# A change to a kernel

A Trainium2 kernel in raw Bass. Each change is traced through the code before it is run; then its result is given, and at the end why.

## The inputs

From the reference program:

~~~python
kernel_name = 'mk_gnn_resnorm_d1_gnn_r8_7c8440'
~~~

The reference program's inputs, by name, type and shape:

~~~text
x: float32 [6250, 128]
src: int32 [200000]
dst: int32 [200000]
edge_attr_256: float32 [200000, 256]
L0_gnn_W1_w: float32 [128, 256]
L0_gnn_W1_b: float32 [128]
L0_gnn_W2_w: float32 [128, 128]
L0_gnn_W2_b: float32 [128]
L0_gnn_W3_w: float32 [128, 128]
L0_gnn_W3_b: float32 [128]
L0_gnn_ln1_g: float32 [128]
L0_gnn_ln1_b: float32 [128]
L0_gnn_d1_w: float32 [512, 128]
L0_gnn_d1_b: float32 [512]
L0_gnn_d2_w: float32 [128, 512]
L0_gnn_d2_b: float32 [128]
L0_gnn_ln2_g: float32 [128]
L0_gnn_ln2_b: float32 [128]
~~~

## The kernel

This version passes the check below.

~~~python
from contextlib import ExitStack
import concourse.bass as bass
from concourse import mybir
ALU = mybir.AluOpType
ACT = mybir.ActivationFunctionType
F32 = mybir.dt.float32
F32R = mybir.dt.float32r
BF16 = mybir.dt.bfloat16
I32 = mybir.dt.int32
P = 128
H = 128
K_IN = 256
KC = K_IN // P
FF = 512
FC = FF // P
NODES = 6250
EDGES = 200000
SCALE = 30.0
EPS = 1e-5
TPB = 4
BLOCK = TPB * P
UNROLL = 4
BLOCKS = -(-EDGES // BLOCK)
TILES = -(-EDGES // P)
PADDED_EDGES = BLOCKS * BLOCK
GROUPS = -(-NODES // (TPB * P))
CPP = GROUPS * TPB
PADDED_NODES = P * CPP
TRASH = PADDED_NODES
ZERO_ROWS = 27
RPP = -(-(CPP + 1) // ZERO_ROWS) * ZERO_ROWS
ROWS = P * RPP
DIV_SHIFT = 14
DIV_MUL = -(-(1 << DIV_SHIFT) // (CPP // 4))
assert CPP % 4 == 0 and all((n // 4 * DIV_MUL) >> DIV_SHIFT == n // CPP for n in range(PADDED_NODES))
assert PADDED_NODES // 4 * DIV_MUL < 1 << 24
FIRST_IDS = 8
TABLES = TPB
WHOLE = 2
PIECE_ROWS = 9
PIECES_AFTER = {2: 2, 3: 2, 4: 2, 5: 2, 6: 2, 7: 2}
FIRST_TABLES = (0, 1) * 4 + (0, 1, 2) * 4 + (0, 1, 2, 3)
NORM3 = 1
NORM2 = 2
PROJECT = 2
FEED = 3
HN = 4
NORM1 = 5
LAYER3 = 6
TURN = 7
TABLES_AHEAD = 8
NORM_LEADS = (NORM1, NORM2, NORM3)
WEIGHT_COLS = {"w1": KC * H, "b1": 1, "w2": H, "w3": H, "d1": FF, "d1b": FC, "d2": FC * H}
ROW_NAMES = ("b3", "g1", "be1", "d2b", "g2", "be2")
class Step:
    def __init__(self, base, n, unroll):
        self.base, self.n, self.unroll = base, n, unroll
        self.slot = n % unroll
    def ahead(self, k):
        return Step(self.base, self.n + k, self.unroll)
    def number(self):
        return self.n if self.base is None else self.base * self.unroll + self.n
    def exists(self, count):
        return self.base is not None or 0 <= self.n < count
def steps(eng, count, unroll, lead, whole=None):
    turns = ((count if whole is None else whole) - lead) // unroll
    loop = turns > 2
    for n in range(-lead, unroll if loop else count):
        yield Step(None, n, unroll)
    if loop:
        with eng.Fori(1, turns) as turn:
            for slot in range(unroll):
                yield Step(turn, slot, unroll)
        for n in range(turns * unroll, count):
            yield Step(None, n, unroll)
def after(eng, sems, step, inc=1, upto=None):
    back = inc - (inc if upto is None else upto)
    if step.base is None:
        if step.n >= 0:
            eng.wait_ge(sems[step.slot], (step.n // step.unroll + 1) * inc - back)
    else:
        assert (step.n // step.unroll + 2) * inc > back
        eng.wait_ge(sems[step.slot], step.base * inc + ((step.n // step.unroll + 1) * inc - back))
def apart(eng):
    eng.nop(nofuse=True)
def build(nc, edges_t, src_cols, x, weights, rows, b2_in, out):
    with ExitStack() as ctx:
        def sb(name, shape, dt=F32):
            return ctx.enter_context(nc.sbuf_tensor(name, shape, dt))
        def ps(name, shape):
            return ctx.enter_context(nc.psum_tensor(name, shape, F32))
        def sem(name):
            return ctx.enter_context(nc.semaphore(name))
        def sems(name, n):
            return [sem(f"{name}{k}") for k in range(n)]
        tables = [nc.dram_tensor(f"node_sums{t}", (ROWS, H), F32, kind="Internal").ap() for t in range(TABLES)]
        rows_ps = ps("rows_ps", [P, TPB, P])
        h1_ps = [ps(f"h1_ps{k}", [P, BLOCK]) for k in range(2)]
        h2_ps = [ps(f"h2_ps{k}", [P, TPB, H]) for k in range(2)]
        sum_ps = [ps(f"sum_ps{k}", [P, TPB, H]) for k in range(2)]
        count_ps = ps("count_ps", [P, CPP])
        ident = sb("ident", [P, P])
        not_before = sb("not_before", [P, P])
        iota_i = sb("iota_i", [P, P], I32)
        iota = sb("iota", [P, P], BF16)
        trash_i = sb("trash_i", [P, 1], I32)
        trash = sb("trash", [P, 1])
        ones3 = sb("ones3", [3, P], BF16)
        zero_h = sb("zero_h", [P, P], BF16)
        x_sb = sb("x_sb", [P, CPP, H])
        zeros = x_sb[:, 0:ZERO_ROWS, :]
        weights_sb = sb("weights_sb", [P, sum(WEIGHT_COLS.values())])
        at, part = 0, {}
        for name, width in WEIGHT_COLS.items():
            part[name] = weights_sb[:, at:at + width]
            at += width
        w1_sb = part["w1"].rearrange("p (k f) -> p k f", k=KC)
        w2_sb, w3_sb, d1_sb, b1_sb, d1b_sb = (part[name] for name in ("w2", "w3", "d1", "b1", "d1b"))
        d2_sb = part["d2"].rearrange("p (c f) -> p c f", c=FC)
        b2_row = sb("b2_row", [3, H])
        b2_rest = sb("b2_rest", [3, 2, H])
        b2_part = sb("b2_part", [3, 3, H], BF16)
        b2_sum = sb("b2_sum", [3, 2, H])
        b2_split = sb("b2_split", [3, H], BF16)
        bcast = sb("bcast", [P, len(ROW_NAMES), H])
        B3, G1, BE1, D2B, G2, BE2 = (bcast[:, k, :] for k in range(len(ROW_NAMES)))
        be1_d2b = sb("be1_d2b", [P, H])
        src_sb = sb("src_sb", [P, BLOCKS, TPB], I32)
        ids = sb("ids", [P, BLOCKS, 3, TPB])
        edge_in = [sb(f"edge_in{k}", [P, KC, BLOCK]) for k in range(UNROLL)]
        ids_now = [sb(f"ids_now{k}", [P, 3, TPB]) for k in range(UNROLL)]
        same = [sb(f"same{k}", [P, TPB, P], F32R) for k in range(UNROLL)]
        rank = [sb(f"rank{k}", [P, TPB]) for k in range(UNROLL)]
        dest_f = [sb(f"dest_f{k}", [P, TPB]) for k in range(UNROLL)]
        dest = [sb(f"dest{k}", [P, TPB], I32) for k in range(UNROLL)]
        hot_p = [sb(f"hot_p{k}", [P, TPB, P], BF16) for k in range(UNROLL)]
        hot_c = [sb(f"hot_c{k}", [P, TPB, CPP], BF16) for k in range(UNROLL)]
        h1 = [sb(f"h1_{k}", [P, BLOCK]) for k in range(2)]
        h2_hi = [sb(f"h2_hi{k}", [P, TPB, H], F32R) for k in range(2)]
        h2_lo = [sb(f"h2_lo{k}", [P, TPB, H], F32R) for k in range(2)]
        sums = [sb(f"sums{k}", [P, TPB, H]) for k in range(UNROLL)]
        tab_in = [sb(f"tab_in{k}", [P, TABLES, TPB, H]) for k in range(2)]
        pair_sum = sb("pair_sum", [P, TABLES // 2, TPB, H])
        agg, hn, hn_t = sums[0:2], sums[2:4], h1
        agg_t = [sb(f"agg_t{k}", [P, BLOCK]) for k in range(2)]
        count_sb = sb("count_sb", [P, CPP])
        xb = sb("xb", [P, CPP, H])
        dh_x = sb("dh_x", [P, TPB, H])
        count_now = sb("count_now", [P, TPB])
        y = [[sb(f"y{k}_{q}", [P, TPB, H]) for q in range(2)] for k in range(3)]
        scaled1 = [sb(f"scaled1_{k}", [P, TPB, H]) for k in range(2)]
        scaled2 = sb("scaled2", [P, TPB, H])
        hb = [sb(f"hb{k}", [P, TPB, H]) for k in range(2)]
        hid = [[edge_in[2 * k + c // KC][:, c % KC, :] for c in range(FC)] for k in range(2)]
        normed = [[sb(f"normed{k}_{q}", [P, TPB, H]) for q in range(2)] for k in range(3)]
        stats = [sb(f"stats{k}", [P, TPB, 6]) for k in range(3)]
        mean_var = [sb(f"mean_var{k}", [P, 3, TPB, 2]) for k in range(2)]
        std = [sb(f"std{k}", [P, 3, TPB]) for k in range(2)]
        rstd = [sb(f"rstd{k}", [P, 3, TPB]) for k in range(2)]
        shift = [sb(f"shift{k}", [P, 3, TPB]) for k in range(2)]
        eps = sb("eps", [P, 1])
        weights_in = sem("weights_in")
        rows_in = sem("rows_in")
        src_in = sems("src_in", 2)
        consts_made = sem("consts_made")
        dve_step = sem("dve_step")
        zeros_made = sem("zeros_made")
        eps_made = sem("eps_made")
        pool_step = sem("pool_step")
        tables_zeroed = sems("tables_zeroed", TABLES)
        pe_const = sem("pe_const")
        edges_in = sems("edges_in", UNROLL)
        ids_ready = sems("ids_ready", UNROLL)
        rows_ready = sems("rows_ready", UNROLL)
        h1_done = sems("h1_done", UNROLL)
        h1_ready = sems("h1_ready", UNROLL)
        h2_done = sems("h2_done", UNROLL)
        h2_hi_ready = sems("h2_hi_ready", UNROLL)
        h2_ready = sems("h2_ready", UNROLL)
        rank_made = sems("rank_made", UNROLL)
        dest_f_made = sems("dest_f_made", UNROLL)
        rows_chosen = sems("rows_chosen", UNROLL)
        sum_done = sems("sum_done", UNROLL)
        sums_ready = sems("sums_ready", UNROLL)
        scattered = [sems(f"scattered{t}_", UNROLL) for t in range(TPB)]
        edges_done = sem("edges_done")
        counts_done = sem("counts_done")
        counts_ready = sem("counts_ready")
        x_all_in = sem("x_all_in")
        tables_in = sems("tables_in", 2)
        pairs_added = sems("pairs_added", 2)
        agg_ready = sems("agg_ready", 2)
        agg_turned = sems("agg_turned", 2)
        agg_t_ready = sems("agg_t_ready", 2)
        dh_done = sems("dh_done", 2)
        dh_x_made = sems("dh_x_made", 2)
        y_made = [sems(f"y{k}_made", 2) for k in range(3)]
        stats_made = [sems(f"stats_made{k}_", 2) for k in range(3)]
        var_ready = [sems(f"var_ready{k}_", 2) for k in range(3)]
        std_ready = sems("std_ready", 2)
        rstd_made = sems("rstd_made", 2)
        shift_ready = sems("shift_ready", 2)
        normed_ready = [sems(f"normed_ready{k}_", 2) for k in range(3)]
        scaled1_made = sems("scaled1_made", 2)
        scaled2_made = sems("scaled2_made", 2)
        hn_ready = sems("hn_ready", 2)
        hb_ready = sems("hb_ready", 2)
        xb_ready = sem("xb_ready")
        row_made = sem("row_made")
        hn_turned = sems("hn_turned", 2)
        hn_t_ready = sems("hn_t_ready", 2)
        hid_done = sems("hid_done", 2)
        hid_ready = sems("hid_ready", 2)
        ff_done = sems("ff_done", 2)
        stored = sems("stored", 2)
        WEIGHTS = 2
        ZERO_DMAS = [RPP // (ZERO_ROWS if t < WHOLE else PIECE_ROWS) for t in range(TABLES)]
        X_GROUPS = 2
        X_DMAS = -(-GROUPS // X_GROUPS)
        PE_CONSTS = 3
        block = ctx.enter_context(nc.Block())
        @block.sync
        def _(sp):
            sp.dma_start(src_sb[:, 0:FIRST_IDS], src_cols[:, 0:FIRST_IDS]).then_inc(src_in[0], 16)
            sp.dma_start(weights_sb[:], weights).then_inc(weights_in, 16)
            sp.dma_start(b2_row[:], b2_in.to_broadcast([3, H])).then_inc(weights_in, 16)
            def load(s):
                after(sp, h1_done, s.ahead(-UNROLL))
                sp.dma_start(edge_in[s.slot][:], edges_t[s.number()]).then_inc(edges_in[s.slot], 16)
            def zero(t, first, count):
                sp.dma_start(tables[t].rearrange("(p r) f -> p r f", p=P)[:, first:first + count],
                             zeros[:, 0:count]).then_inc(tables_zeroed[t], 16)
            pieces = [(t, first) for t in range(WHOLE, TABLES) for first in range(0, RPP, PIECE_ROWS)]
            def load_first(n):
                load(Step(None, n, UNROLL))
                for t, first in [pieces.pop(0) for _ in range(PIECES_AFTER.get(n, 0))]:
                    zero(t, first, PIECE_ROWS)
            load_first(0)
            load_first(1)
            sp.wait_ge(zeros_made, 2)
            for t in range(WHOLE):
                for first in range(0, RPP, ZERO_ROWS):
                    zero(t, first, ZERO_ROWS)
            for n in range(2, UNROLL):
                load_first(n)
            sp.dma_start(src_sb[:, FIRST_IDS:], src_cols[:, FIRST_IDS:]).then_inc(src_in[1], 16)
            sp.dma_start(bcast[:], rows.to_broadcast([P, len(ROW_NAMES) * H]).rearrange(
                "p (k f) -> p k f", f=H)).then_inc(rows_in, 16)
            def load_x(first, count):
                first, end = first * TPB, min(first + count, GROUPS) * TPB
                sp.dma_start(x_sb[:, first:end, :], x.rearrange("(p c) f -> p c f", p=P)[:, first:end]
                             ).then_inc(x_all_in, 16)
            groups_of_x = 0
            for s in steps(sp, BLOCKS, UNROLL, UNROLL, TILES // TPB):
                if s.ahead(UNROLL).exists(BLOCKS):
                    if s.base is not None:
                        load(s.ahead(UNROLL))
                    elif s.n >= 0:
                        load_first(s.n + UNROLL)
                if s.base is None and s.n > BLOCKS - 2 * UNROLL:
                    if groups_of_x == 0:
                        for t in range(TABLES):
                            sp.wait_ge(tables_zeroed[t], 16 * ZERO_DMAS[t])
                    after(sp, h1_done, s)
                    load_x(groups_of_x, X_GROUPS)
                    groups_of_x += X_GROUPS
            while groups_of_x < X_DMAS * X_GROUPS:
                load_x(groups_of_x, X_GROUPS)
                groups_of_x += X_GROUPS
            def nodes(ap, g):
                return ap.rearrange("(p g c) f -> g p c f", g=GROUPS, c=TPB)[g]
            def load_tables(s):
                after(sp, agg_ready, s.ahead(-2))
                for t in range(TABLES):
                    sp.dma_start(tab_in[s.slot][:, t], nodes(tables[t][0:PADDED_NODES], s.number())
                                 ).then_inc(tables_in[s.slot], 16)
            def store(s):
                after(sp, normed_ready[2], s)
                sp.dma_start(nodes(out, s.number()), normed[2][s.slot][:]).then_inc(stored[s.slot], 16)
            sp.wait_ge(edges_done, 1)
            for s in steps(sp, GROUPS, 2, TABLES_AHEAD + 1):
                if s.ahead(TABLES_AHEAD + 1).exists(GROUPS):
                    load_tables(s.ahead(TABLES_AHEAD + 1))
                if s.exists(GROUPS):
                    store(s)
            for q in range(2):
                sp.wait_ge(stored[q], 16 * ((GROUPS + 1 - q) // 2))
        @block.gpsimd
        def _(pool):
            nc.gpsimd.memset(zeros[:, ZERO_ROWS // 2:], 0.0).then_inc(zeros_made, 1)
            nc.gpsimd.memset(ident[:], 0.0).then_inc(pool_step, 1)
            nc.gpsimd.memset(not_before[:], 1.0).then_inc(pool_step, 1)
            pool.wait_ge(pool_step, 2)
            nc.gpsimd.affine_select(out=ident[:], in_=ident[:], compare_op=ALU.not_equal, fill=1.0, base=0,
                                    pattern=[[-1, P]], channel_multiplier=1).then_inc(consts_made, 1)
            nc.gpsimd.affine_select(out=not_before[:], in_=not_before[:], compare_op=ALU.is_ge, fill=0.0, base=0,
                                    pattern=[[-1, P]], channel_multiplier=1).then_inc(consts_made, 1)
            nc.gpsimd.iota(iota_i[:], [[1, P]], base=0, channel_multiplier=0).then_inc(consts_made, 1)
            nc.gpsimd.iota(trash_i[:], [[0, 1]], base=TRASH, channel_multiplier=1).then_inc(consts_made, 1)
            def table_of(tile):
                return FIRST_TABLES[tile] if tile < len(FIRST_TABLES) else tile % TPB
            def wait_for_table(tile):
                before = [i for i in range(tile) if table_of(i) == table_of(tile)]
                if before:
                    after(pool, scattered[before[-1] % TPB], Step(None, before[-1] // TPB, UNROLL), 16)
                else:
                    pool.wait_ge(tables_zeroed[table_of(tile)], 16 * ZERO_DMAS[table_of(tile)])
            def scatter(s):
                after(pool, sums_ready, s)
                after(pool, rows_chosen, s)
                for t in range(TPB if s.base is not None else min(TPB, TILES - s.n * TPB)):
                    if s.base is None:
                        wait_for_table(s.n * TPB + t)
                    else:
                        after(pool, scattered[t], s.ahead(-1), 16)
                    table = tables[t if s.base is not None else table_of(s.n * TPB + t)]
                    apart(pool)
                    pool.indirect_dma_start(
                        table, bass.IndirectOffsetOnAxis(ap=dest[s.slot][:, t:t + 1], axis=0),
                        sums[s.slot][:, t, :], None, compute_op=ALU.add).then_inc(scattered[t][s.slot], 16)
            assert len(FIRST_TABLES) <= (2 * UNROLL - 1) * TPB
            for s in steps(pool, BLOCKS, UNROLL, UNROLL, TILES // TPB):
                if s.ahead(UNROLL).exists(BLOCKS):
                    scatter(s.ahead(UNROLL))
            for t in range(TPB):
                for k in range(UNROLL):
                    pool.wait_ge(scattered[t][k], 16 * len(range(k * TPB + t, TILES, UNROLL * TPB)))
            pool.sem_inc(edges_done, 1)
            def add_tables(s):
                q = s.slot
                after(pool, tables_in, s, 16 * TABLES)
                after(pool, agg_turned, s.ahead(-2))
                after(pool, agg_ready, s.ahead(-1))
                for k in range(TABLES // 2):
                    nc.gpsimd.tensor_tensor(pair_sum[:, k], tab_in[q][:, 2 * k], tab_in[q][:, 2 * k + 1],
                                            ALU.add).then_inc(pairs_added[q], 1)
                after(pool, pairs_added, s, TABLES // 2)
                nc.gpsimd.tensor_tensor(agg[q][:], pair_sum[:, 0], pair_sum[:, 1], ALU.add).then_inc(agg_ready[q], 1)
            def add_d2b(s):
                after(pool, scaled1_made, s)
                after(pool, y_made[1], s.ahead(-2))
                nc.gpsimd.tensor_tensor(hb[s.slot][:], scaled1[s.slot][:], be1_d2b[:].unsqueeze(1).to_broadcast([P, TPB, H]),
                                        ALU.add).then_inc(hb_ready[s.slot], 1)
            def third_input(s):
                q = s.slot
                after(pool, normed_ready[1], s)
                after(pool, y_made[2], s.ahead(-1))
                nc.gpsimd.tensor_tensor(scaled2[:], normed[1][q][:], G2.unsqueeze(1).to_broadcast([P, TPB, H]),
                                        ALU.mult).then_inc(scaled2_made[q], 1)
                after(pool, scaled2_made, s)
                after(pool, normed_ready[2], s.ahead(-2))
                apart(pool)
                nc.gpsimd.tensor_tensor(y[2][q][:], scaled2[:], xb[:, bass.ds(s.number() * TPB, TPB), :],
                                        ALU.add).then_inc(y_made[2][q], 1)
            pool.wait_ge(row_made, 1)
            pool.wait_ge(xb_ready, 1)
            for s in steps(pool, GROUPS, 2, TABLES_AHEAD):
                if s.ahead(NORM3).exists(GROUPS):
                    third_input(s.ahead(NORM3))
                if s.ahead(HN).exists(GROUPS):
                    add_d2b(s.ahead(HN))
                if s.ahead(TABLES_AHEAD).exists(GROUPS):
                    add_tables(s.ahead(TABLES_AHEAD))
        @block.scalar
        def _(act):
            def relu1(s):
                after(act, h1_done, s)
                after(act, h2_done, s.ahead(-2))
                nc.scalar.activation(h1[s.slot % 2][:], h1_ps[s.slot % 2][:], ACT.Relu,
                                     bias=b1_sb[:, 0:1]).then_inc(h1_ready[s.slot], 1)
            def relu2(s):
                after(act, h2_done, s)
                after(act, sum_done, s.ahead(-2))
                nc.scalar.activation(h2_hi[s.slot % 2][:], h2_ps[s.slot % 2][:], ACT.Relu).then_inc(h2_hi_ready[s.slot], 1)
            def take_sums(s):
                after(act, sum_done, s)
                for t in range(TPB):
                    after(act, scattered[t], s.ahead(-UNROLL), 16)
                nc.scalar.copy(sums[s.slot][:], sum_ps[s.slot % 2][:]).then_inc(sums_ready[s.slot], 1)
            act.wait_ge(weights_in, 16 * WEIGHTS)
            for s in steps(act, BLOCKS, UNROLL, 2, TILES // TPB):
                if s.ahead(2).exists(BLOCKS):
                    relu1(s.ahead(2))
                if s.ahead(1).exists(BLOCKS):
                    relu2(s.ahead(1))
                if s.exists(BLOCKS):
                    take_sums(s)
            act.wait_ge(counts_done, 1)
            nc.scalar.mul(count_sb[:], count_ps[:], 1.0 / SCALE).then_inc(counts_ready, 1)
            def take_agg(s):
                after(act, agg_turned, s)
                after(act, dh_done, s.ahead(-2))
                nc.scalar.copy(agg_t[s.slot][:], rows_ps[:].rearrange("p t n -> p (t n)")).then_inc(agg_t_ready[s.slot], 1)
            def take_hn(s):
                after(act, hn_turned, s)
                after(act, hid_done, s.ahead(-2), FC)
                nc.scalar.copy(hn_t[s.slot][:], sum_ps[0][:].rearrange("p t n -> p (t n)")).then_inc(hn_t_ready[s.slot], 1)
            def take_hidden(s, c):
                after(act, hid_done, s, FC, c + 1)
                after(act, ff_done, s.ahead(-2))
                nc.scalar.activation(hid[s.slot][c], h1_ps[c % 2][:], ACT.Relu,
                                     bias=d1b_sb[:, c:c + 1]).then_inc(hid_ready[s.slot], 1)
            def root(step, norms):
                for k, s in norms:
                    after(act, var_ready[k], s)
                q = step.slot
                after(act, rstd_made, step.ahead(-2))
                nc.scalar.activation(std[q][:], mean_var[q][:, :, :, 1], ACT.Sqrt, bias=eps[:, 0:1]
                                     ).then_inc(std_ready[q], 1)
            def normalize(step, k, s):
                q = step.slot
                after(act, shift_ready, step)
                after(act, [scaled1_made, scaled2_made][k] if k < 2 else stored, s.ahead(-2), 1 if k < 2 else 16)
                for t in range(TPB):
                    op = nc.scalar.activation(normed[k][s.slot][:, t, :], y[k][s.slot][:, t, :], ACT.Identity,
                                              bias=shift[q][:, k, t:t + 1], scale=rstd[q][:, k, t:t + 1])
                op.then_inc(normed_ready[k][s.slot], 1)
            act.wait_ge(eps_made, 3)
            def normalize_all(s, of=range(3)):
                for k in of:
                    if s.ahead(NORM_LEADS[k] - 1).exists(GROUPS):
                        normalize(s.ahead(NORM1 - 1), k, s.ahead(NORM_LEADS[k] - 1))
            for s in steps(act, GROUPS, 2, TURN):
                feeds = s.ahead(FEED).exists(GROUPS)
                if feeds:
                    take_hn(s.ahead(FEED))
                for k in range(3):
                    normalize_all(s, [k])
                    if feeds:
                        take_hidden(s.ahead(FEED), k)
                if feeds:
                    take_hidden(s.ahead(FEED), 3)
                if s.ahead(TURN).exists(GROUPS):
                    take_agg(s.ahead(TURN))
                norms = [(k, s.ahead(lead)) for k, lead in enumerate(NORM_LEADS) if s.ahead(lead).exists(GROUPS)]
                if norms:
                    root(s.ahead(NORM1), norms)
        @block.tensor
        def _(pe):
            pe.wait_ge(consts_made, 4)
            pe.wait_ge(weights_in, 16 * WEIGHTS)
            pe.wait_ge(pe_const, PE_CONSTS)
            nc.tensor.matmul(count_ps[:], zero_h[:], zero_h[:, 0:CPP], start=True, stop=False)
            def spread_ids(s):
                after(pe, ids_ready, s)
                after(pe, rank_made, s.ahead(-1))
                for t in range(TPB):
                    mm = nc.tensor.transpose(rows_ps[:, t, :], ids_now[s.slot][:, 0, t:t + 1].to_broadcast([P, P]), ident[:])
                mm.then_inc(rows_ready[s.slot], 1)
            def layer1(s):
                after(pe, edges_in, s, 16)
                after(pe, h1_ready, s.ahead(-2))
                for k in range(KC):
                    mm = nc.tensor.matmul(h1_ps[s.slot % 2][:], w1_sb[:, k, :], edge_in[s.slot][:, k, :],
                                          start=(k == 0), stop=(k == KC - 1))
                mm.then_inc(h1_done[s.slot], 1)
            def layer2(s):
                after(pe, h1_ready, s)
                after(pe, h2_ready, s.ahead(-2))
                h2o = h2_ps[s.slot % 2]
                nc.tensor.matmul(h2o[:], ones3[:], b2_split[:].unsqueeze(1).to_broadcast([3, TPB, H]),
                                 start=True, stop=False)
                for t in range(TPB):
                    mm = nc.tensor.matmul(h2o[:, t, :], h1[s.slot % 2][:, t * P:(t + 1) * P], w2_sb[:],
                                          start=False, stop=(t == TPB - 1))
                mm.then_inc(h2_done[s.slot], 1)
            def sum_same(s):
                after(pe, rank_made, s)
                after(pe, h2_ready, s)
                after(pe, sums_ready, s.ahead(-2))
                for t in range(TPB):
                    for part in (h2_hi, h2_lo):
                        nc.tensor.matmul(sum_ps[s.slot % 2][:, t, :], same[s.slot][:, t, :], part[s.slot % 2][:, t, :],
                                         start=(part is h2_hi), stop=(part is h2_lo))
                after(pe, rows_chosen, s)
                for t in range(TPB):
                    mm = nc.tensor.matmul(count_ps[:], hot_p[s.slot][:, t, :], hot_c[s.slot][:, t, :],
                                          start=False, stop=False)
                mm.then_inc(sum_done[s.slot], 1)
            for s in steps(pe, BLOCKS, UNROLL, 2, TILES // TPB):
                if s.ahead(2).exists(BLOCKS):
                    spread_ids(s.ahead(2))
                    layer1(s.ahead(2))
                if s.ahead(1).exists(BLOCKS):
                    layer2(s.ahead(1))
                if s.exists(BLOCKS):
                    sum_same(s)
            nc.tensor.matmul(count_ps[:], zero_h[:], zero_h[:, 0:CPP], start=False, stop=True).then_inc(counts_done, 1)
            last = Step(None, BLOCKS - 1, UNROLL)
            after(pe, rank_made, last)
            after(pe, h2_ready, last)
            after(pe, sums_ready, last)
            after(pe, sums_ready, last.ahead(-1))
            def turn_agg(s):
                after(pe, agg_ready, s)
                after(pe, agg_t_ready, s.ahead(-1))
                for t in range(TPB):
                    mm = nc.tensor.transpose(rows_ps[:, t, :], agg[s.slot][:, t, :], ident[:])
                mm.then_inc(agg_turned[s.slot], 1)
            def layer3(s):
                after(pe, agg_t_ready, s)
                after(pe, dh_x_made, s.ahead(-1))
                for t in range(TPB):
                    mm = nc.tensor.matmul(h2_ps[0][:, t, :], agg_t[s.slot][:, t * P:(t + 1) * P], w3_sb[:],
                                          start=True, stop=True)
                mm.then_inc(dh_done[s.slot], 1)
            def turn_hn(s):
                after(pe, hn_ready, s)
                after(pe, hn_t_ready, s.ahead(-1))
                for t in range(TPB):
                    mm = nc.tensor.transpose(sum_ps[0][:, t, :], hn[s.slot][:, t, :], ident[:])
                mm.then_inc(hn_turned[s.slot], 1)
            def hidden(s, c):
                if c == 0:
                    after(pe, hn_t_ready, s)
                if c < 2:
                    after(pe, hid_ready, s.ahead(-1), FC, c + 3)
                else:
                    after(pe, hid_ready, s, FC, c - 1)
                nc.tensor.matmul(h1_ps[c % 2][:], d1_sb[:, c * P:(c + 1) * P], hn_t[s.slot][:],
                                 start=True, stop=True).then_inc(hid_done[s.slot], 1)
            def project(s, t):
                if t == 0:
                    after(pe, y_made[1], s.ahead(-1))
                    after(pe, hid_ready, s, FC)
                for c in range(FC):
                    mm = nc.tensor.matmul(h2_ps[1][:, t, :], hid[s.slot][c][:, t * P:(t + 1) * P], d2_sb[:, c, :],
                                          start=(c == 0), stop=(c == FC - 1))
                if t == TPB - 1:
                    mm.then_inc(ff_done[s.slot], 1)
            for s in steps(pe, GROUPS, 2, TURN):
                if s.ahead(FEED).exists(GROUPS):
                    turn_hn(s.ahead(FEED))
                for k in range(TPB):
                    if s.ahead(FEED).exists(GROUPS):
                        hidden(s.ahead(FEED), k)
                    if s.ahead(PROJECT).exists(GROUPS):
                        project(s.ahead(PROJECT), k)
                if s.ahead(LAYER3).exists(GROUPS):
                    layer3(s.ahead(LAYER3))
                if s.ahead(TURN).exists(GROUPS):
                    turn_agg(s.ahead(TURN))
        @block.vector
        def _(dve):
            half = ZERO_ROWS // 2
            nc.vector.memset(zeros[:, 0:half], 0.0).then_inc(zeros_made, 1)
            nc.vector.memset(eps[:], EPS).then_inc(eps_made, 1)
            for q in range(2):
                nc.vector.memset(mean_var[q][:], 1.0).then_inc(eps_made, 1)
            nc.vector.memset(zero_h[:], 0.0).then_inc(pe_const, 1)
            nc.vector.memset(ones3[:], 1.0).then_inc(pe_const, 1)
            done = [0]
            def then(instruction):
                done[0] += 1
                instruction.then_inc(dve_step, 1)
                dve.wait_ge(dve_step, done[0])
            def work_out_ids(a, b):
                node, part, col = (ids[:, a:b, k, :] for k in range(3))
                div = src_sb[:, a:b]
                then(nc.vector.tensor_copy(node, div))
                then(nc.vector.tensor_scalar(div, div, 2, None, ALU.logical_shift_right))
                then(nc.vector.tensor_scalar(div, div, DIV_MUL, None, ALU.mult))
                then(nc.vector.tensor_scalar(div, div, DIV_SHIFT, None, ALU.logical_shift_right))
                then(nc.vector.tensor_copy(part, div))
                then(nc.vector.scalar_tensor_tensor(out=col, in0=part, scalar=-float(CPP), in1=node,
                                                    op0=ALU.mult, op1=ALU.add))
            dve.wait_ge(src_in[0], 16)
            work_out_ids(0, FIRST_IDS)
            dve.wait_ge(consts_made, 4)
            then(nc.vector.tensor_copy(iota[:], iota_i[:]))
            then(nc.vector.tensor_copy(trash[:], trash_i[:]))
            dve.wait_ge(weights_in, 16 * WEIGHTS)
            then(nc.vector.tensor_copy(b2_part[:, 0], b2_row[:]))
            then(nc.vector.tensor_tensor(b2_rest[:, 0], b2_row[:], b2_part[:, 0], ALU.subtract))
            then(nc.vector.tensor_copy(b2_part[:, 1], b2_rest[:, 0]))
            then(nc.vector.tensor_tensor(b2_rest[:, 1], b2_rest[:, 0], b2_part[:, 1], ALU.subtract))
            then(nc.vector.tensor_copy(b2_part[:, 2], b2_rest[:, 1]))
            then(nc.vector.tensor_scalar(b2_sum[:, 0], b2_part[:, 0], ident[0:3, 0:1], None, ALU.mult))
            then(nc.vector.scalar_tensor_tensor(out=b2_sum[:, 1], in0=b2_part[:, 1], scalar=ident[0:3, 1:2],
                                                in1=b2_sum[:, 0], op0=ALU.mult, op1=ALU.add))
            nc.vector.scalar_tensor_tensor(out=b2_split[:], in0=b2_part[:, 2], scalar=ident[0:3, 2:3],
                                           in1=b2_sum[:, 1], op0=ALU.mult, op1=ALU.add).then_inc(pe_const, 1)
            def take_ids(s):
                after(dve, rows_ready, s.ahead(-UNROLL))
                after(dve, rows_chosen, s.ahead(-UNROLL))
                nc.vector.tensor_copy(ids_now[s.slot][:], ids[:, s.number()]).then_inc(ids_ready[s.slot], 1)
            def compare(s):
                k = s.slot
                after(dve, rows_ready, s)
                after(dve, ids_ready, s)
                after(dve, sum_done, s.ahead(-UNROLL))
                for t in range(TPB):
                    op = nc.vector.scalar_tensor_tensor(
                        out=same[k][:, t, :], in0=rows_ps[:, t, :], scalar=ids_now[k][:, 0, t:t + 1],
                        in1=not_before[:], op0=ALU.is_equal, op1=ALU.mult, accum_out=rank[k][:, t:t + 1])
                op.then_inc(rank_made[k], 1)
            def choose_rows(s):
                k = s.slot
                for t in range(TPB):
                    after(dve, scattered[t], s.ahead(-UNROLL), 16)
                after(dve, rank_made, s)
                nc.vector.tensor_scalar(dest_f[k][:], rank[k][:], 1.5, trash[:, 0:1],
                                        ALU.is_gt, ALU.mult).then_inc(dest_f_made[k], 1)
                after(dve, dest_f_made, s)
                nc.vector.tensor_tensor(dest[k][:], dest_f[k][:], ids_now[k][:, 0, :], ALU.max).then_inc(rows_chosen[k], 1)
            def one_hot(s):
                k = s.slot
                for t in range(TPB):
                    nc.vector.tensor_scalar(hot_p[k][:, t, :], iota[:], ids_now[k][:, 1, t:t + 1], None, ALU.is_equal)
                    nc.vector.tensor_scalar(hot_c[k][:, t, :], iota[:, 0:CPP], ids_now[k][:, 2, t:t + 1],
                                                 None, ALU.is_equal)
            def low_part(s):
                after(dve, h2_hi_ready, s)
                after(dve, sum_done, s.ahead(-2))
                nc.vector.scalar_tensor_tensor(out=h2_lo[s.slot % 2][:], in0=h2_ps[s.slot % 2][:], scalar=0.0,
                                               in1=h2_hi[s.slot % 2][:].bitcast(F32), op0=ALU.max,
                                               op1=ALU.subtract).then_inc(h2_ready[s.slot], 1)
            for s in steps(dve, BLOCKS, UNROLL, 3, TILES // TPB):
                if s.ahead(3).exists(BLOCKS):
                    take_ids(s.ahead(3))
                if s.ahead(2).exists(BLOCKS):
                    compare(s.ahead(2))
                if s.base is None and s.n == UNROLL - 1:
                    dve.wait_ge(src_in[1], 16)
                    work_out_ids(FIRST_IDS, BLOCKS)
                    dve.wait_ge(rows_in, 16)
                    nc.vector.tensor_tensor(be1_d2b[:], BE1, D2B, ALU.add).then_inc(row_made, 1)
                if s.ahead(1).exists(BLOCKS):
                    low_part(s.ahead(1))
                if s.ahead(2).exists(BLOCKS):
                    one_hot(s.ahead(2))
                    choose_rows(s.ahead(2))
            dve.wait_ge(x_all_in, 16 * X_DMAS)
            nc.vector.tensor_tensor(xb[:], x_sb[:], BE2.unsqueeze(1).to_broadcast([P, CPP, H]), ALU.add).then_inc(xb_ready, 1)
            def row_over(ap):
                return ap.unsqueeze(1).to_broadcast([P, TPB, H])
            def statistics(k, s):
                after(dve, y_made[k], s)
                after(dve, var_ready[k], s.ahead(-1))
                for t in range(TPB):
                    op = nc.vector.bn_stats(stats[k][:, t, :], y[k][s.slot][:, t, :])
                op.then_inc(stats_made[k][s.slot], 1)
            def variance(step, k, s):
                q = step.slot
                after(dve, stats_made[k], s)
                after(dve, shift_ready, step.ahead(-2))
                apart(dve)
                for t in range(TPB):
                    op = nc.vector.bn_aggr(mean_var[q][:, k, t, :], stats[k][:, t, :])
                op.then_inc(var_ready[k][s.slot], 1)
            def first_input(s):
                q, c = s.slot, s.number() * TPB
                after(dve, dh_done, s)
                after(dve, y_made[0], s.ahead(-1))
                nc.vector.tensor_copy(count_now[:], count_sb[:, bass.ds(c, TPB)])
                nc.vector.scalar_tensor_tensor(out=dh_x[:], in0=h2_ps[0][:], scalar=1.0 / SCALE,
                                               in1=x_sb[:, bass.ds(c, TPB), :], op0=ALU.mult,
                                               op1=ALU.add).then_inc(dh_x_made[q], 1)
                after(dve, dh_x_made, s)
                after(dve, normed_ready[0], s.ahead(-2))
                for t in range(TPB):
                    op = nc.vector.scalar_tensor_tensor(out=y[0][q][:, t, :], in0=B3, scalar=count_now[:, t:t + 1],
                                                        in1=dh_x[:, t, :], op0=ALU.mult, op1=ALU.add)
                op.then_inc(y_made[0][q], 1)
            def scale_first(s):
                after(dve, normed_ready[0], s)
                after(dve, hn_ready, s.ahead(-2))
                after(dve, hb_ready, s.ahead(-2))
                nc.vector.tensor_tensor(scaled1[s.slot][:], normed[0][s.slot][:], row_over(G1),
                                        ALU.mult).then_inc(scaled1_made[s.slot], 1)
            def shift_first(s):
                after(dve, scaled1_made, s)
                after(dve, hn_turned, s.ahead(-2))
                nc.vector.tensor_tensor(hn[s.slot][:], scaled1[s.slot][:], row_over(BE1),
                                        ALU.add).then_inc(hn_ready[s.slot], 1)
            def second_input(s):
                q = s.slot
                after(dve, ff_done, s)
                after(dve, hb_ready, s)
                after(dve, normed_ready[1], s.ahead(-2))
                nc.vector.tensor_tensor(y[1][q][:], h2_ps[1][:], hb[q][:], ALU.add).then_inc(y_made[1][q], 1)
            def reciprocals(step, s):
                q = step.slot
                after(dve, std_ready, step)
                for k, lead in enumerate(NORM_LEADS):
                    if s.ahead(lead - 2).exists(GROUPS):
                        after(dve, normed_ready[k], s.ahead(lead - 2))
                nc.vector.reciprocal(rstd[q][:], std[q][:]).then_inc(rstd_made[q], 1)
                after(dve, rstd_made, step)
                nc.vector.scalar_tensor_tensor(out=shift[q][:], in0=mean_var[q][:, :, :, 0], scalar=-1.0, in1=rstd[q][:],
                                               op0=ALU.mult, op1=ALU.mult).then_inc(shift_ready[q], 1)
            dve.wait_ge(counts_ready, 1)
            for s in steps(dve, GROUPS, 2, NORM1):
                step = s.ahead(NORM1)
                first, second, third, scales = (s.ahead(lead) for lead in (NORM1, NORM2, NORM3, HN))
                if first.exists(GROUPS):
                    first_input(first)
                    statistics(0, first)
                if scales.exists(GROUPS):
                    scale_first(scales)
                if first.exists(GROUPS):
                    variance(step, 0, first)
                if scales.exists(GROUPS):
                    shift_first(scales)
                if third.exists(GROUPS):
                    statistics(2, third)
                if second.exists(GROUPS):
                    second_input(second)
                if third.exists(GROUPS):
                    variance(step, 2, third)
                if second.exists(GROUPS):
                    statistics(1, second)
                    variance(step, 1, second)
                if first.exists(GROUPS) or third.exists(GROUPS):
                    reciprocals(step, s)
def kernel(x, src, dst, edge_attr_256, L0_gnn_W1_w, L0_gnn_W1_b, L0_gnn_W2_w, L0_gnn_W2_b, L0_gnn_W3_w,
           L0_gnn_W3_b, L0_gnn_ln1_g, L0_gnn_ln1_b, L0_gnn_d1_w, L0_gnn_d1_b, L0_gnn_d2_w, L0_gnn_d2_b,
           L0_gnn_ln2_g, L0_gnn_ln2_b):
    import numpy as np
    import concourse.bacc as bacc
    from concourse.bass_utils import run_bass_kernel_spmd
    def chunks(a):
        t = np.asarray(a).T
        return t.reshape(-1, P, t.shape[1]).transpose(1, 0, 2).reshape(P, -1)
    def row(a):
        return np.asarray(a).reshape(1, -1)
    def column(a, n=P):
        return np.ascontiguousarray(np.asarray(a).reshape(-1, n).T)
    edge_pad = PADDED_EDGES - EDGES
    edges = np.pad(np.asarray(edge_attr_256), ((0, edge_pad), (0, 0)))
    edges_t = np.ascontiguousarray(edges.reshape(BLOCKS, BLOCK, KC, P).transpose(0, 3, 2, 1))
    src_cols = column(np.pad(np.asarray(src), (0, edge_pad), constant_values=NODES)).reshape(P, BLOCKS, TPB)
    by_partition = {
        "w1": chunks(L0_gnn_W1_w), "b1": column(L0_gnn_W1_b), "w2": chunks(L0_gnn_W2_w),
        "w3": chunks(L0_gnn_W3_w), "d1": chunks(L0_gnn_d1_w), "d1b": column(L0_gnn_d1_b),
        "d2": chunks(L0_gnn_d2_w),
    }
    arrays = {
        "edges_t": edges_t,
        "src_cols": src_cols,
        "x": np.pad(np.asarray(x), ((0, PADDED_NODES - NODES), (0, 0))),
        "weights": np.concatenate([by_partition[name] for name in WEIGHT_COLS], axis=1),
        "rows": np.concatenate([row(a) for a in (L0_gnn_W3_b, L0_gnn_ln1_g, L0_gnn_ln1_b, L0_gnn_d2_b,
                                                 L0_gnn_ln2_g, L0_gnn_ln2_b)], axis=1),
        "b2_in": row(L0_gnn_W2_b),
    }
    nc = bacc.Bacc("TRN2", target_bir_lowering=False, num_devices=1)
    aps = {n: nc.dram_tensor(n, a.shape, mybir.dt.from_np(a.dtype), kind="ExternalInput").ap()
           for n, a in arrays.items()}
    out = nc.dram_tensor("out", (PADDED_NODES, H), F32, kind="ExternalOutput").ap()
    build(nc, out=out, **aps)
    result = run_bass_kernel_spmd(nc, [arrays], core_ids=[0])
    return result.results[0]["out"][:NODES]
~~~

## The check

Each version is built for the chip and then run in the instruction-level simulator with its race detector on. The run must end, and the outputs must be finite and agree with the reference within bounds. A version can fail by a data race, a semaphore race, a deadlock, NaN or inf, wrong values, a read of memory that it has not written, or a refusal by the build. The simulator fills memory that was never written with NaN and refuses most reads of bytes that still belong to an earlier tile. The race detector takes semaphore waits and drains, with what follows from them, as order. Queue order serves between TensorE's matmuls and transposes, except in the row-tile case below; on another engine it does not order a compute instruction's write after an earlier compute instruction's read, whatever the distance. It also counts as data races, when nothing orders them, two engines on one PSUM bank and 32-partition quadrant, reads included; two matmuls from different row tiles of one tiling mode into one bank and quadrant; and two Pool instructions in which different Q7 cores both read or both write the same 16 partitions, the cores being counted from each operand's start partition. A wait on an engine's compute instruction covers its earlier compute instructions. Most reads of SBUF or PSUM bytes last written under another tensor's name are refused, padding included.

## Change 1, to the kernel above

~~~diff
--- before.py
+++ after.py
@@ -38,8 +38,9 @@
 TABLES = TPB
 WHOLE = 2
 PIECE_ROWS = 9
-PIECES_AFTER = {2: 2, 3: 2, 4: 2, 5: 2, 6: 2, 7: 2}
-FIRST_TABLES = (0, 1) * 4 + (0, 1, 2) * 4 + (0, 1, 2, 3)
+PACE = 2
+AHEAD_OF_PIECES = 5
+FIRST_TABLES = (0, 1) * 7 + (2, 0, 1) * 4
 NORM3 = 1
 NORM2 = 2
 PROJECT = 2
@@ -62,13 +63,13 @@
         return self.n if self.base is None else self.base * self.unroll + self.n
     def exists(self, count):
         return self.base is not None or 0 <= self.n < count
-def steps(eng, count, unroll, lead, whole=None):
+def steps(eng, count, unroll, lead, whole=None, first_turn=1):
     turns = ((count if whole is None else whole) - lead) // unroll
-    loop = turns > 2
-    for n in range(-lead, unroll if loop else count):
+    loop = turns > first_turn + 1
+    for n in range(-lead, first_turn * unroll if loop else count):
         yield Step(None, n, unroll)
     if loop:
-        with eng.Fori(1, turns) as turn:
+        with eng.Fori(first_turn, turns) as turn:
             for slot in range(unroll):
                 yield Step(turn, slot, unroll)
         for n in range(turns * unroll, count):
@@ -230,20 +231,26 @@
             def zero(t, first, count):
                 sp.dma_start(tables[t].rearrange("(p r) f -> p r f", p=P)[:, first:first + count],
                              zeros[:, 0:count]).then_inc(tables_zeroed[t], 16)
-            pieces = [(t, first) for t in range(WHOLE, TABLES) for first in range(0, RPP, PIECE_ROWS)]
-            def load_first(n):
-                load(Step(None, n, UNROLL))
-                for t, first in [pieces.pop(0) for _ in range(PIECES_AFTER.get(n, 0))]:
-                    zero(t, first, PIECE_ROWS)
-            load_first(0)
-            load_first(1)
+            load(Step(None, 0, UNROLL))
+            load(Step(None, 1, UNROLL))
             sp.wait_ge(zeros_made, 2)
             for t in range(WHOLE):
                 for first in range(0, RPP, ZERO_ROWS):
                     zero(t, first, ZERO_ROWS)
-            for n in range(2, UNROLL):
-                load_first(n)
+                if t == 0:
+                    load(Step(None, 2, UNROLL))
+            for n in range(3, AHEAD_OF_PIECES):
+                load(Step(None, n, UNROLL))
             sp.dma_start(src_sb[:, FIRST_IDS:], src_cols[:, FIRST_IDS:]).then_inc(src_in[1], 16)
+            pieces = [(t, first) for t in range(WHOLE, TABLES) for first in range(0, RPP, PIECE_ROWS)]
+            loaded = AHEAD_OF_PIECES
+            for k, (t, first) in enumerate(pieces):
+                tile = k * PACE
+                if tile % TPB == 0:
+                    load(Step(None, loaded, UNROLL))
+                    loaded += 1
+                after(sp, scattered[tile % TPB], Step(None, tile // TPB, UNROLL), 16)
+                zero(t, first, PIECE_ROWS)
             sp.dma_start(bcast[:], rows.to_broadcast([P, len(ROW_NAMES) * H]).rearrange(
                 "p (k f) -> p k f", f=H)).then_inc(rows_in, 16)
             def load_x(first, count):
@@ -251,12 +258,12 @@
                 sp.dma_start(x_sb[:, first:end, :], x.rearrange("(p c) f -> p c f", p=P)[:, first:end]
                              ).then_inc(x_all_in, 16)
             groups_of_x = 0
-            for s in steps(sp, BLOCKS, UNROLL, UNROLL, TILES // TPB):
+            for s in steps(sp, BLOCKS, UNROLL, UNROLL, TILES // TPB, first_turn=2):
                 if s.ahead(UNROLL).exists(BLOCKS):
                     if s.base is not None:
                         load(s.ahead(UNROLL))
-                    elif s.n >= 0:
-                        load_first(s.n + UNROLL)
+                    elif s.n + UNROLL >= loaded:
+                        load(s.ahead(UNROLL))
                 if s.base is None and s.n > BLOCKS - 2 * UNROLL:
                     if groups_of_x == 0:
                         for t in range(TABLES):
@@ -623,13 +630,13 @@
                 if s.base is None and s.n == UNROLL - 1:
                     dve.wait_ge(src_in[1], 16)
                     work_out_ids(FIRST_IDS, BLOCKS)
-                    dve.wait_ge(rows_in, 16)
-                    nc.vector.tensor_tensor(be1_d2b[:], BE1, D2B, ALU.add).then_inc(row_made, 1)
                 if s.ahead(1).exists(BLOCKS):
                     low_part(s.ahead(1))
                 if s.ahead(2).exists(BLOCKS):
                     one_hot(s.ahead(2))
                     choose_rows(s.ahead(2))
+            dve.wait_ge(rows_in, 16)
+            nc.vector.tensor_tensor(be1_d2b[:], BE1, D2B, ALU.add).then_inc(row_made, 1)
             dve.wait_ge(x_all_in, 16 * X_DMAS)
             nc.vector.tensor_tensor(xb[:], x_sb[:], BE2.unsqueeze(1).to_broadcast([P, CPP, H]), ALU.add).then_inc(xb_ready, 1)
             def row_over(ap):
~~~

### Trace

1. Hunks in order.
 - Constants: `PIECES_AFTER` goes; `PACE = 2` and `AHEAD_OF_PIECES = 5` come. `FIRST_TABLES` becomes 14 tiles on tables 0/1 and then (2,0,1) four times, 26 entries.
 - `steps` gains `first_turn`, which sets the static prefix and the `Fori` start.
 - SP prologue: loads 0 and 1, zeroing of tables 0 and 1 with load 2 between, loads 3 and 4, the rest of `src_sb`, then 12 pieces. Each piece waits on a `scattered` semaphore, with a load before every second one. `bcast` follows.
 - SP main loop: `first_turn=2`, and static loads only from `loaded` on.
 - DVE: the `rows_in` wait and the `be1_d2b` add move from n=3 to after the edge loop.

2. Numbers. BLOCKS=391, TILES=1563, TILES//TPB=390, CPP=52, RPP=54. `ZERO_DMAS` = [2,2,6,6]. `pieces` holds 6 for table 2 (k=0..5) and 6 for table 3 (k=6..11). With `tile = k * PACE` the awaited tiles are 0,2,..,10 for table 2 and 12,14,..,22 for table 3.

3. Are the loads contiguous? Prologue: 0,1,2,3,4. In the pieces loop `tile % TPB == 0` holds at k=0,2,4,6,8,10, giving loads 5..10, so `loaded` ends at 11. Main loop: turns=(390-4)//4=96, and 96>3, so n runs -4..7 statically. `s.n + UNROLL >= loaded` holds only at n=7, load 11. Turn 2 slot 0 loads 2*4+0+4=12. Turn 95 slot 3 loads 387. The tail n=384.. loads 388, 389, 390. Each block is loaded once.

4. Load waits. `load` waits on `h1_done` of block n-4: load 4 waits slot 0 ≥1, load 10 waits slot 2 ≥2, load 12 waits slot 0 ≥ 2+1=3, the third completion (block 8). The reuse of `edge_in` is thus ordered, and the next increment of `h1_done` in that slot needs the very load gated by the wait.

5. For the other engines `first_turn=1` gives turns > 2 and range(-lead, unroll), `Fori(1, turns)`, exactly as before.

6. Which table does each static tile take? Tiles 0..13 alternate 0,1. Tiles 14..25 are 2,0,1,2,0,1,2,0,1,2,0,1. Tile 26 takes 26%4=2, 27 takes 3, and 28..31 take 0..3. Pool covers blocks 0..7 statically, that is tiles 0..31, and the assertion 26 <= 28 holds.

7. Pool waits at those tiles. Tile 14 is the first on table 2: `tables_zeroed[2]` ≥ 96. Tile 27 is the first on table 3: ≥ 96. Tile 26 waits on tile 23, tile 28 on 24, 29 on 25, 30 on 26, 31 on 27. In the loop, block 8 tile t waits `scattered[t][3]` ≥ 1*16+16=32, which is block 7's tile t, on the same table t. No two read-modify-writes of one table are in flight together, and no table is scattered into before all its zeroing has landed.

8. Is there a cycle between SP and Pool? Table 2's last piece waits on tile 10, and tile 14 needs it: 10 precedes 14. Table 3's last piece waits on tile 22, and tile 27 needs it: 22 precedes 27. Tiles 14..22 use tables 0, 1 and 2 only.

9. Is there a cycle through loads? PE reaches `sum_same(b)` after `layer1(b+2)`, so scattering block b needs load b+2. Piece k=0 waits on block 0 with loads through 5 issued; k=2 on block 1 with 6; k=4 on block 2 with 7; k=10 and 11 on block 5 with 10, where 7 suffices. Load 10 itself waits on h1 of block 6, made at PE step 4 after `sum_same(3)`. That needs `sums_ready` of block 1 and nothing later from SP. In DVE, `choose_rows(7)` waits on scatters of block 3 (tiles 12..15). Tile 14 there needs table 2's pieces, whose last wait is tile 10 in block 2. Scattering block 2 does not depend on `choose_rows(7)`, so nothing closes a loop.

10. DVE at n=3 still waits `src_in[1]`. SP issues that DMA after load 4, which waits only for h1 of block 0, and it comes before any piece. Had the `rows_in` wait stayed at n=3, `low_part(4)` would sit behind a DMA that needs block 5 scattered; the diff moves it behind the loop, where all static pieces can finish.

11. Moved readers of `bcast`. DVE's B3, G1, BE1 and BE2 uses all follow the new `dve.wait_ge(rows_in, 16)`. Pool reads `G2` and `be1_d2b` only after `pool.wait_ge(row_made, 1)`, and `row_made` comes from a DVE instruction behind that wait. The edge phase reads neither.

12. Can a different DMA's increments meet SP's new `scattered` waits? The Trainium skill's DMA page warns that two DMAs in flight on one semaphore can fill a count early. Tile 0's semaphore next gets tile 16; 2→18, 4→20, 6→22, 8→24, 10→26. All are beyond tile 14, which Pool issues only after SP passed the tile 10 wait. Tiles 12..22 next get 28..38, all beyond tile 27, gated by SP's last piece. Values: tile 12 is slot 3 ≥16; tile 16 is block 4, slot 0, ≥32; tile 22 is slot 1 ≥32. Each wait is ordered before the next increment. Also, `take_sums` and `choose_rows` hold each slot until its old scatters land, so the DMAs sharing one semaphore do not overlap.

13. Does `zeros` stay zero? It aliases `x_sb[:, 0:27]`. The pieces read at most 9 rows, after `zeros_made` ≥ 2. `load_x` begins in the tail at n=384, and SP first waits for 32, 32, 96, 96 on `tables_zeroed`. No overwrite meets a late piece.

14. Pieces cover rows 0,9,..,45 with width 9, all 54 rows per partition, so table 3 is wholly written. Table choice only regroups the edge sums; `add_tables` adds all four. No operand kind or buffer size changes.

15. Weighing: no fault was found. The riskiest new accesses are the late zero writes of tables 2 and 3 against scatters. They are closed by `pool.wait_ge(tables_zeroed[table_of(tile)], 16 * ZERO_DMAS[table_of(tile)])`, with tiles 14 and 27 lying beyond the tiles SP awaits. The version is forecast to pass.

Verdict before the run: it passes the check (chance of passing: 93 in 100).

### Result

The version passed the check.

## Why change 1 passed

A near version deadlocked:

~~~text
DeadlockException: Deadlock detected!
simulate(): machine quiescent with 11 timeline(s) still parked — deadlock:
  Core 0: DVE waits for SP, SP waits for PL, PL waits for ACT, ACT waits for PE, PE waits for DVE.
  The program has branches, so an instruction said to be still to come may never run.
  Core 0: DVE is stuck at I-2530 (TensorCopy, kernel.py:567): src_in1 (Sem103) is 0 and must be >= 16. SP I-102 (DMACopy, kernel.py:253) would add 16, but comes 5 instructions after I-93, where SP is stuck.
[cut]
~~~

From that version to this one:

~~~diff
--- before.py
+++ after.py
@@ -242,4 +242,5 @@
             for n in range(3, AHEAD_OF_PIECES):
                 load(Step(None, n, UNROLL))
+            sp.dma_start(src_sb[:, FIRST_IDS:], src_cols[:, FIRST_IDS:]).then_inc(src_in[1], 16)
             pieces = [(t, first) for t in range(WHOLE, TABLES) for first in range(0, RPP, PIECE_ROWS)]
             loaded = AHEAD_OF_PIECES
@@ -251,5 +252,4 @@
                 after(sp, scattered[tile % TPB], Step(None, tile // TPB, UNROLL), 16)
                 zero(t, first, PIECE_ROWS)
-            sp.dma_start(src_sb[:, FIRST_IDS:], src_cols[:, FIRST_IDS:]).then_inc(src_in[1], 16)
             sp.dma_start(bcast[:], rows.to_broadcast([P, len(ROW_NAMES) * H]).rearrange(
                 "p (k f) -> p k f", f=H)).then_inc(rows_in, 16)
@@ -631,6 +631,4 @@
                     dve.wait_ge(src_in[1], 16)
                     work_out_ids(FIRST_IDS, BLOCKS)
-                    dve.wait_ge(rows_in, 16)
-                    nc.vector.tensor_tensor(be1_d2b[:], BE1, D2B, ALU.add).then_inc(row_made, 1)
                 if s.ahead(1).exists(BLOCKS):
                     low_part(s.ahead(1))
@@ -638,4 +636,6 @@
                     one_hot(s.ahead(2))
                     choose_rows(s.ahead(2))
+            dve.wait_ge(rows_in, 16)
+            nc.vector.tensor_tensor(be1_d2b[:], BE1, D2B, ALU.add).then_inc(row_made, 1)
             dve.wait_ge(x_all_in, 16 * X_DMAS)
             nc.vector.tensor_tensor(xb[:], x_sb[:], BE2.unsqueeze(1).to_broadcast([P, CPP, H]), ALU.add).then_inc(xb_ready, 1)
~~~

The change makes SP wait on scatters between zero pieces, so anything DVE needs early must not sit behind those waits. At n=3 DVE runs `dve.wait_ge(src_in[1], 16)` before `low_part(4)`. Piece k=8 waits on tile 16, in block 4, whose sums need `low_part(4)`.

In the near version the `src_sb[:, FIRST_IDS:]` load followed all the pieces. The message gives the cycle: `src_in1` is 0, SP is stuck before the DMA that would add 16, SP waits for Pool, Pool for ACT, ACT for PE, PE for DVE. The SP wait is likely the one on tile 16; the message does not name it. Here that load comes after load 4, which needs only `h1_done` of block 0, and before every piece.

`rows_in` had the same shape, because `bcast` still follows the pieces. Left at n=3, its wait would hold `low_part(4)` again; that variant alone was not run. It now follows the edge loop.

The late pieces stay safe because Pool waits for 96 on `tables_zeroed` at tiles 14 and 27, while SP's last awaited tiles are 10 and 22. The deciding rule comes from the code and the message: a wait must not stand ahead of work that its own increment depends on.

On a chip. No chip run of this version is shown, and a pass in the simulator leaves that open.

The trace in hindsight. The forecast was right. Step 10 decided it: `src_in[1]` is fed before any piece, and `rows_in` no longer stands ahead of `low_part(4)`. Steps 8 and 9 close the remaining circular paths: table 2 needs tile 10 before tile 14, table 3 needs tile 22 before tile 27, and block 5 needs loads only through 7. Recounted, loads 0 to 390 occur once each, and the awaited semaphore values in steps 4, 7 and 12 hold. The pass settles the doubts about circular waits and shared `scattered` semaphores for the simulator only. The near run bears out the `src_in[1]` half of step 10; its `rows_in` half was not run alone. No step rested on left-out lines.

To carry over. When a DMA queue gains waits on downstream progress, list every DMA queued behind them and check that no consumer waits for one of those before doing the work the new waits need.
